# A change to a kernel

A Trainium2 kernel in raw Bass. Each change is traced through the code before it is run; then its result is given, and at the end why.

## The inputs

From the reference program:

~~~python
kernel_name = 'mk_decoder_preln_d1_seqx_r8_2adb53'
~~~

The reference program's inputs, by name, type and shape:

~~~text
x: float32 [32, 64, 512]
ctx_4096: float32 [32, 64, 512]
pos_BxS2: int32 [32, 64]
mask_BxSxS2_ik0: int32 [32, 64, 64]
L0_attn_in_proj_w: float32 [512, 2048]
L0_attn_conv_w: float32 [1024, 4]
L0_attn_conv_b: float32 [1024]
L0_attn_x_proj_w: float32 [64, 1024]
L0_attn_dt_proj_w: float32 [1024, 32]
L0_attn_dt_bias: float32 [1024]
L0_attn_A_log: float32 [1024, 16]
L0_attn_D_param: float32 [1024]
L0_attn_out_proj_w: float32 [512, 1024]
L0_attn_dt_ln_w: float32 [32]
L0_attn_B_ln_w: float32 [16]
L0_attn_C_ln_w: float32 [16]
L0_xattn_Wq: float32 [512, 4096]
L0_xattn_Wk: float32 [512, 1024]
L0_xattn_Wv: float32 [512, 1024]
L0_xattn_Wo: float32 [4096, 512]
L0_ffn_A_w: float32 [512, 512]
L0_ffn_B_w: float32 [512, 512]
L0_ffn_Wq_w: float32 [16, 512]
L0_ffn_keys: float32 [64, 16]
~~~

## The kernel

This version passes the check below. Parts that the changes do not touch are left out, as marked.

~~~python
from contextlib import ExitStack
import numpy as np
import concourse.bass as bass
from concourse import mybir
F32 = mybir.dt.float32
I32 = mybir.dt.int32
U32 = mybir.dt.uint32
BF16 = mybir.dt.bfloat16
F32R = mybir.dt.float32r
ALU = mybir.AluOpType
ACT = mybir.ActivationFunctionType
AX = mybir.AxisListType
P = 128
BATCH, SEQ, E = 32, 64, 512
NTOK = BATCH * SEQ
T = 512
NBLK = NTOK // T
TT = T // P
NB = T // SEQ
KE = E // P
DIN, NS, KC, R = 1024, 16, 4, 32
DT_TILES = DIN // P
SSM = R + 2 * NS
HEADS, KVH, D = 32, 8, 128
PAIRS = HEADS // 2
# ... lines 26 to 37 left out
        self.sem = ctx.enter_context(nc.semaphore(name))
        self.per = per
    def upto(self, block, index):
        return block * self.per + (index + 1 + LEAD)
class Chain:
    def __init__(self, eng, stage, block):
        self.eng, self.stage, self.block, self.n = eng, stage, block, 0
# ... lines 45 to 51 left out
def build(nc, a, out):
    ctx = ExitStack()
    with ctx:
# ... lines 55 to 84 left out
        qp = sb("qp", [P, NB, 2 * SEQ])
        qr = sb("qr", [P, 2, T])
# ... lines 87 to 89 left out
        pr = sb("pr", [P, NB, SEQ])
        pzsc = sb("pzsc", [P, 2, T])
        oT = sb("oT", [P, 2, T])
        cosT = sb("cosT", [P, T])
        sinT = sb("sinT", [P, T])
        mask = sb("mask", [P, NB, SEQ], I32)
# ... lines 96 to 124 left out
        sc = pzsc[:, 1, :].rearrange("p (b k) -> p b k", k=SEQ)
        turning = [(qp[:, :, :].rearrange("p b w -> p (b w)").rearrange("p (g t) -> p g t", t=T), qr[:, :, :]),
# ... lines 127 to 140 left out
        def tab(b, t):
            if b in (0, 3):
                two = (cosT[:, :], sinT[:, :]) if b == 0 else (
# ... lines 144 to 155 left out
        pq = pb("pq", [P, 2, 512])
        pk = pb("pk", [P, 2, 512])
        q2 = qr[:, :, :].rearrange("p h t -> p (h t)").rearrange("p (b q) -> p b q", q=2 * SEQ)
        def accs(n):
            return acc[:, n, :]
        def bank(n):
            return pq[:, n, :] if n < 2 else pk[:, n - 2, :]
        def silu_z(s):
            return sz[:, s, :] if s < 4 else xnT[:, s - 4, :]
        def decays(c):
            return (pq if c % 2 == 0 else pk)[:, :, :].rearrange("p d t -> p (d t)")
# ... lines 167 to 184 left out
        inputs = [x[:, :, :].rearrange("p a t -> p (a t)") for x in (qp, qr)]
        def stage(name, per):
            return Stage(nc, ctx, name, per)
# ... lines 188 to 223 left out
        ln1t = stage("ln1_transposed", KE)
        xnr = stage("xnT_ready", KE)
        inx = stage("in_proj_x", DT_TILES)
# ... lines 227 to 229 left out
        ssd = stage("ssm_done", 1)
        ssqd = stage("ssm_squared", 1)
        ssg = stage("ssm_mean_square", 1)
# ... lines 233 to 236 left out
        dtd = stage("dt_proj", DT_TILES)
# ... lines 238 to 246 left out
        dar = stage("decay_ready", NS * NCH)
        inr = stage("scan_input_ready", NS * NCH)
        scd = stage("scan_done", NS * NCH)
        hcd = stage("state_times_c", NS * NCH)
        s_pid = sem("pos_index_ready")
        kc1 = stage("pool_k_times_cos", KVH // 2)
        kc2 = stage("pool_k_times_sin", KVH // 2)
        kcd = stage("pool_k_turned", KVH // 2)
# ... lines 255 to 266 stand in the diff
        vrdy = stage("v_ready", KVH)
        sd = stage("scores_done", PAIRS)
        srd = stage("scores_read", PAIRS)
        scf = stage("scores_prefilled", 1)
        smx = stage("scores_max", PAIRS)
        exd = stage("exp_done", PAIRS)
        rcp = stage("sum_inverted", PAIRS)
        prdy = stage("probs_ready", PAIRS)
        ptd = stage("probs_transposed", PAIRS)
        ptr = stage("probsT_ready", PAIRS)
        pvd = stage("pv_done", PAIRS)
        ordy = stage("o_ready", PAIRS)
        wod = stage("wo_done", PAIRS)
        s_actl = sem("activations_lo")
        wqh = stage("wq_hi", PAIRS)
        wqs = stage("wq_split", PAIRS)
        woh = stage("wo_hi", PAIRS)
        wos = stage("wo_split", PAIRS)
        olo = stage("o_lo_ready", PAIRS)
# ... lines 286 to 289 left out
        ln3t = stage("ln3_transposed", KE)
        x3r = stage("x3T_ready", KE)
        rqd = stage("router_q", 1)
        rqr = stage("router_q_ready", 1)
        rsd = stage("router_scores", 1)
        rmd = stage("router_max", 1)
        rex = stage("router_exp", 1)
        awd = stage("a_proj", TT)
        zgd = stage("z_gated", TT)
        zgt = stage("z_transposed", KE)
# ... lines 300 to 318 left out
        def wa_base(i):
            if isinstance(i, int) and i == 0:
                return W_DT
            full = PAIRS + 2 * W_DT + W_KE
            return (i - 1) * full + (3 * W_DT - (W_DT if isinstance(i, int) and i == NBLK else 0))
        def wb_base(i):
            return 0 if isinstance(i, int) and i == 0 else (i - 1) * (PAIRS + W_DT + W_KE) + W_DT
        def wa_half(i):
            if isinstance(i, int):
                return wa_base(i) // 2
            return (i - 1) * ((PAIRS + 2 * W_DT + W_KE) // 2) + 3 * W_DT // 2
        def wb_half(i):
            return wb_base(i) // 2 if isinstance(i, int) else (i - 1) * ((PAIRS + W_DT + W_KE) // 2) + W_DT // 2
        def wa_places(mamba, attn, nxt):
            at_x = (PAIRS if attn else 0) + (W_DT if mamba else 0)
            return (2 if attn else 0), at_x, at_x + (W_DT if nxt else 0)
        def wb_places(mamba, attn):
            at_o = PAIRS if attn else 0
# ... lines 337 to 343 left out
        def lead(eng, *stages):
            for s in stages:
                eng.sem_inc(s.sem if isinstance(s, Stage) else s, LEAD)
# ... lines 347 to 361 left out
        def _(eng):
# ... lines 363 to 376 left out
            lead(eng, s_out)
# ... lines 378 to 387 left out
            def one(i, mamba, attn, nxt):
# ... lines 389 to 428 left out
                def load_tables(b):
                    for c, to in enumerate((cosT, sinT)):
# ... lines 431 to 451 left out
                def step(jj, p, tail):
                    if attn:
                        if not tail:
                            load_wa_j(i, z_uses + 2, jj, p, a["wq"][jj * 2 + (2 + p)])
                            if p == 0 and mamba:
                                eng.wait_ge(sd.sem, sd.upto(blk, 1) + jj * 2)
# ... lines 458 to 463 left out
                            elif mamba:
                                eng.wait_ge(vd.sem, vd.upto(blk, jj))
                                hold(eng)
                                eng.dma_start(wv[:, :, :], a["wv"][jj + 1]).then_inc(s_wv, 16)
                    if attn and not (tail and p == 1):
                        load_wb_j(i, jj, p + 1, a["wo"][jj * 2 + (1 + p)])
                    if mamba and not tail:
# ... lines 471 to 475 left out
                elif attn:
                    for jj in range(NS // 2):
                        for p in range(2):
                            step(jj, p, jj == NS // 2 - 1)
                        if jj < NS // 2 - 1:
                            if jj >= 1:
                                eng.wait_ge(pvd.sem, pvd.upto(blk, 2 * jj - 1))
# ... lines 483 to 493 left out
                if mamba:
                    if attn:
                        eng.wait_ge(q1r.sem, q1r.upto(blk, PAIRS - 1))
                        hold(eng)
                        eng.wait_ge(q2r.sem, q2r.upto(blk, PAIRS - 1))
# ... lines 499 to 507 left out
                if mamba:
# ... lines 509 to 514 left out
                    if nxt:
                        eng.wait_ge(vd.sem, vd.upto(i, -1))
# ... lines 517 to 519 left out
                    else:
                        eng.wait_ge(pvd.sem, pvd.upto(i, -1))
# ... lines 522 to 524 left out
                    for h in range(2):
                        eng.dma_start(mask[h * SEQ:(h + 1) * SEQ, :, :], a["mask"][i]).then_inc(s_mask, 16)
# ... lines 527 to 555 left out
        def _(eng):
            lead(eng, ln1r, ln2r, ln3r, wqh, wqs, woh, wos, kc1, kc2, kcd)
# ... lines 558 to 577 left out
            def one(i, mamba, attn, nxt):
                def split(raw, two, hi, both, value):
                    G.tensor_scalar(two[0], raw, 1.0, None, ALU.mult).then_inc(hi.sem, 1)
                    eng.wait_ge(hi.sem, value(hi))
                    G.tensor_tensor(two[1], raw, two[0].bitcast(F32), ALU.subtract).then_inc(both.sem, 1)
                def split_wq(jj, o):
                    p = o % 2
                    eng.wait_ge(s_wa[p], (wa_half(i) + (o // 2 + 1) + jj) * 16)
                    eng.wait_ge(qd.sem, qd.upto(i - 1, o - 2) + jj * 2)
# ... lines 587 to 590 left out
                def split_wo(jj, o):
                    p = o % 2
                    eng.wait_ge(s_wb[p], (wb_half(i) + (o // 2 + 1) + jj) * 16)
                    eng.wait_ge(wod.sem, wod.upto(i - 1, o - 2) + jj * 2)
# ... lines 595 to 598 left out
                def split_step(jj, p, tail):
                    if not tail:
                        split_wq(jj, p + 2)
                    if not (tail and p == 1):
# ... lines 603 to 615 left out
                def feed(jj, p, c, first):
# ... lines 617 to 624 left out
                    G.tensor_tensor(
                        inputs[c % 2].rearrange("p (d t) -> p d t", t=T), u[:, 2 * c:2 * c + 2, :],
                        bc[:, p, 0:1, :].to_broadcast([P, 2, T]), ALU.mult).then_inc(inr.sem, 1)
# ... lines 628 to 648 left out
                if not mamba:
                    for c in range(NCH):
                        eng.wait_ge(s_y[c], summed(i - 1, c, NS))
                    eng.wait_ge(zgt.sem, zgt.upto(i - 2, 0))
# ... lines 653 to 677 left out
                def turn_pair(m):
# ... lines 679 to 682 left out
                    G.tensor_tensor(raw, raw, cosT[:, :].unsqueeze(1).to_broadcast(two), ALU.mult).then_inc(kc1.sem, 1)
                    G.tensor_tensor(swp, swp, sinT[:, :].unsqueeze(1).to_broadcast(two), ALU.mult).then_inc(kc2.sem, 1)
# ... lines 685 to 690 left out
                    G.tensor_tensor(raw, raw, swp, ALU.subtract).then_inc(kcd.sem, 1)
# ... lines 692 to 694 left out
                if nxt:
                    if attn:
# ... lines 697 to 699 left out
                        eng.wait_ge(exd.sem, exd.upto(i - 1, PAIRS - 1))
                        hold(eng)
                        eng.wait_ge(pvd.sem, pvd.upto(i - 1, PAIRS - 1))
# ... lines 703 to 718 left out
        def _(eng):
            lead(eng, xnr, cv0, xcr, ssqd, ssr, dtv, spe, spl, dar, qrd, vrdy, y0r, scf, exd, ptr, ordy,
                 x3r, rqr, rex, zgr, szr, qTr)
            S = nc.scalar
            eng.wait_ge(s_const, 16 * 9)
            S.activation(aneg[:, :, :], aneg[:, :, :], ACT.Exp).then_inc(s_aneg, 1)
            def evacuate(to, banks, done, ready, b):
                for k in range(KE):
                    eng.wait_ge(done.sem, done.upto(b, k))
                    S.activation(to[:, k, :], banks(k), ACT.Copy).then_inc(ready.sem, 1)
            def convolve(b):
                for s in range(DT_TILES + 1):
                    if s < DT_TILES:
                        eng.wait_ge(inx.sem, inx.upto(b, s))
                        S.activation(xc[:, s, :], acc[:, s % 4, :], ACT.Identity, bias=chan[:, 0, s:s + 1],
                                     scale=cw[:, s, KC - 1:KC]).then_inc(cv0.sem, 1)
                    if s >= 1:
                        eng.wait_ge(cv.sem, cv.upto(b, s - 1))
                        S.activation(xc[:, s - 1, :], xc[:, s - 1, :], ACT.Silu).then_inc(xcr.sem, 1)
            evacuate(xnT, bank, ln1t, xnr, 0)
            convolve(0)
# ... lines 740 to 749 stand in the diff
                    S.activation(vt[:, :, :], pk[:, 1, :].rearrange("p (t d) -> p t d", d=D),
                                 ACT.Copy).then_inc(vrdy.sem, 1)
                def prefill():
                    eng.wait_ge(exd.sem, exd.upto(blk, -1))
                    if mamba:
                        eng.wait_ge(s_kst[1], blk * 32 + 32)
                    S.activation(sc[:, :, :], zeros[:, :].rearrange("p (b k) -> p b k", k=SEQ), ACT.Copy,
                                 bias=MASKED).then_inc(scf.sem, 1)
                def exps(jj, o):
                    eng.wait_ge(smx.sem, smx.upto(blk, o) + jj * 2)
                    for b in range(NB):
                        ins = S.activation(pr[:, b, :], sc[:, b, :], ACT.Exp, bias=mx[:, b:b + 1],
                                           accum_out=sm[:, b:b + 1])
                    ins.then_inc(exd.sem, 1)
                def normalise(jj, o):
                    eng.wait_ge(rcp.sem, rcp.upto(blk, o) + jj * 2)
                    for b in range(NB):
                        ins = S.activation(pr[:, b, :], pr[:, b, :], ACT.Copy, scale=sm[:, b:b + 1])
                    ins.then_inc(prdy.sem, 1)
                def evac_pt(jj, p):
                    eng.wait_ge(ptd.sem, ptd.upto(blk, p) + jj * 2)
                    eng.wait_ge(pvd.sem, pvd.upto(blk, p - 1) + jj * 2)
                    S.activation(pz[:, :, :], pk[:, p, :].rearrange("p (t r) -> p t r", r=P),
                                 ACT.Copy).then_inc(ptr.sem, 1)
                def evac_o(jj, p):
                    eng.wait_ge(pvd.sem, pvd.upto(blk, p) + jj * 2)
                    eng.wait_ge(wod.sem, wod.upto(blk, p - 1) + jj * 2)
                    o_ps = pk[:, :, :].rearrange("p b (t h q) -> p t b h q", h=2, q=SEQ)
                    to = oT if mamba else oT2[0]
                    for h in range(2):
                        ins = S.activation(to[:, h, :].rearrange("p (t b q) -> p t b q", b=2, q=SEQ),
                                           o_ps[:, :, :, h, :], ACT.Copy)
                    ins.then_inc(ordy.sem, 1)
                def decay(jj, p, c):
                    eng.wait_ge(scd.sem, scd.upto(i, NCH * p + c - 2) + jj * (2 * NCH))
                    for d in range(2):
                        s = 2 * c + d
                        to = (dA[:, c % 2, :] if attn else decays(c))[:, d * T:(d + 1) * T].rearrange(
                            "p (b t) -> p b t", t=SEQ)
                        ins = S.activation(to[:, :, 1:SEQ],
                                           dt[:, s, :].rearrange("p (b t) -> p b t", t=SEQ)[:, :, 1:SEQ],
                                           ACT.Exp, scale=aneg[:, s, bass.ds(jj * 2 + p, 1)])
                    ins.then_inc(dar.sem, 1)
                def step(jj, p, tail):
                    last = tail and p == 1
                    if attn:
                        evac_pt(jj, p)
# ... lines 797 to 807 stand in the diff
                    if not mamba and not tail:
                        swap_q(jj, p + 2)
                    if mamba and attn and not last:
                        normalise(jj, p + 1)
                    if mamba and attn and not tail and p == 1:
                        evac_v(jj + 1)
                if attn:
                    prefill()
                if mamba:
                    eng.wait_ge(ssd.sem, ssd.upto(i, 0))
                    S.activation(ssq[:, :], acc[0:SSM, 0, :], ACT.Square).then_inc(ssqd.sem, 1)
                    eng.wait_ge(ssv.sem, ssv.upto(i, 0))
                    S.activation(rms[:, :], rms[:, :], ACT.Sqrt).then_inc(ssr.sem, 1)
# ... lines 821 to 825 left out
                if mamba:
                    for s in range(DT_TILES):
                        eng.wait_ge(dtd.sem, dtd.upto(i, s))
                        S.activation(u[:, s, :], acc[:, s % 4, :], ACT.Abs, bias=chan[:, 1, s:s + 1])
                        if s == 0 and attn and (not isinstance(i, int) or i > 1):
                            eng.wait_ge(s_out, blk * 16 + LEAD)
                        S.activation(dt[:, s, :], acc[:, s % 4, :], ACT.Relu,
# ... lines 833 to 837 left out
                if mamba:
                    eng.wait_ge(dtv.sem, dtv.upto(i, DT_TILES - 1))
                    for c in range(NCH):
                        S.activation(u[:, 2 * c:2 * c + 2, :], u[:, 2 * c:2 * c + 2, :], ACT.Exp,
                                     scale=-1.0).then_inc(spe.sem, 1)
                    for c in range(NCH):
                        eng.wait_ge(spe.sem, spe.upto(i, c))
                        S.activation(hs[:, c, :], u[:, 2 * c:2 * c + 2, :].rearrange("p d t -> p (d t)"),
                                     ACT.Ln, bias=1.0).then_inc(spl.sem, 1)
                    eng.wait_ge(yr.sem, yr.upto(i, -1))
                    for s in range(4):
                        eng.wait_ge(inz.sem, inz.upto(i, s))
                        S.activation(silu_z(s), acc[:, s % 4, :], ACT.Silu).then_inc(szr.sem, 1)
                    for c in range(NCH):
# ... lines 852 to 856 left out
                        for d in (2 * c, 2 * c + 1):
                            ins = S.activation(xc[:, d, :], xc[:, d, :], ACT.Copy, scale=chan[:, 2, d:d + 1])
                        ins.then_inc(y0r.sem, 1)
                    eng.wait_ge(inz.sem, inz.upto(i, DT_TILES - 1))
                    for s in range(4, DT_TILES):
                        S.activation(silu_z(s), acc[:, s % 4, :], ACT.Silu).then_inc(szr.sem, 1)
                def read_unit(at, what, b, g):
# ... lines 864 to 867 left out
                    S.activation(early_to[at % 2][:, :], acc[:, 2 + at % 2, :], ACT.Copy,
# ... lines 869 to 888 left out
                def tail():
                    def copy_tile(to, done, ready, t):
                        eng.wait_ge(done.sem, done.upto(blk, t))
                        S.activation(to[:, :, t * P:(t + 1) * P], pk[:, t % 2, :].rearrange("p (k r) -> p k r", r=P),
                                     ACT.Copy).then_inc(ready.sem, 1)
                    def route_q(t):
                        eng.wait_ge(rqd.sem, rqd.upto(blk, t))
                        S.activation(k2T[0:RD, t * P:(t + 1) * P], pq[0:RD, 0, t * P:(t + 1) * P],
                                     ACT.Copy).then_inc(rqr.sem, 1)
                    def gate_exp(t):
                        eng.wait_ge(rmd.sem, rmd.upto(blk, t))
                        S.activation(gex(nxt)[:, t, :], pq[:, 1, t * EXPERTS:(t + 1) * EXPERTS], ACT.Exp,
                                     bias=negm[:, t:t + 1]).then_inc(rex.sem, 1)
                    copy_tile(x3T, ln3t, x3r, 0)
                    copy_tile(x3T, ln3t, x3r, 1)
                    for t in range(TT):
                        route_q(t)
                        if t + 2 < TT:
                            copy_tile(x3T, ln3t, x3r, t + 2)
                        gate_exp(t)
                    for t in range(TT):
                        copy_tile(zgT, zgt, zgr, t)
                if not mamba:
                    tail()
                    return
                if attn:
                    evacuate(x3T, lambda k: acc[:, k, :], ln3t, x3r, blk)
                if nxt:
                    eng.wait_ge(yr.sem, yr.upto(i, DT_TILES - 1))
                    evacuate(xnT, bank, ln1t, xnr, i + 1)
                if attn:
                    eng.wait_ge(rqd.sem, rqd.upto(blk, 0))
                    S.activation(rq(nxt), pq[0:RD, 0, :], ACT.Copy).then_inc(rqr.sem, 1)
                    eng.wait_ge(rmd.sem, rmd.upto(blk, 0))
                    for t in range(TT):
                        ins = S.activation(gex(nxt)[:, t, :], pq[:, 1, t * EXPERTS:(t + 1) * EXPERTS], ACT.Exp,
# ... lines 925 to 928 left out
                if attn:
                    evacuate(zgT, bank, zgt, zgr, blk)
# ... lines 931 to 936 left out
        def _(eng):
            lead(eng, ln1, ln1n, cv, ssv, ssi, sstr, spd, ur, inr, ch_n, ch_c, ch_f, scd, hcd, qt1, qt2, kt1, kt2, qrdy,
                 krdy, q1r, q2r, srd, smx, rcp, prdy, x2r, ln3, ln3n, rmd, zgd, outr, ch_a, yr, x1r,
# ... lines 940 to 943 left out
            V.tensor_scalar(aneg[:, :, :], aneg[:, :, :], -1.0, None, ALU.mult).then_inc(s_aneg, 1)
            def norm(ch, x, to, b, variance, rstd, done):
# ... lines 946 to 954 left out
                for t in range(TT):
                    V.tensor_scalar(to[:, t, :], x[:, t, :], mv[:, t, 0:1], rs[:, t:t + 1], ALU.subtract,
                                    ALU.mult).then_inc(done.sem, 1)
            def norm_in(b):
                ch = Chain(eng, ch_n, b)
                eng.wait_ge(s_x, b * 16 + 16)
                eng.wait_ge(ln1t.sem, ln1t.upto(b, -1))
                norm(ch, xm, xn1, b, ln1, ln1r, ln1n)
                ch.end()
            def convolve(b):
                ch = Chain(eng, ch_c, b)
                for s in range(DT_TILES):
                    eng.wait_ge(cv0.sem, cv0.upto(b, s))
                    x3 = acc[:, s % 4, :].rearrange("p (b t) -> p b t", t=SEQ)
                    y3 = xc[:, s, :].rearrange("p (b t) -> p b t", t=SEQ)
                    for d in range(1, KC):
                        ins = V.scalar_tensor_tensor(
                            out=y3[:, :, d:SEQ], in0=x3[:, :, 0:SEQ - d], scalar=cw[:, s, KC - 1 - d:KC - d],
                            in1=y3[:, :, d:SEQ], op0=ALU.mult, op1=ALU.add)
# ... lines 974 to 978 left out
            def ssm_rows(i):
                eng.wait_ge(ssg.sem, ssg.upto(i, 0))
# ... lines 981 to 984 left out
                V.scalar_tensor_tensor(out=ssmT[:, :], in0=acc[0:SSM, 0, :], scalar=lnw[:, 0:1], in1=rms[:, :],
                                       op0=ALU.mult, op1=ALU.mult).then_inc(sstr.sem, 1)
            def softplus(i, ch):
                for c in range(NCH):
# ... lines 989 to 991 left out
                    ch(V.tensor_scalar(v, e, 1.0, 1.0, ALU.add, ALU.subtract))
                    eng.wait_ge(spl.sem, spl.upto(i, c))
                    ch(V.scalar_tensor_tensor(out=l, in0=e, scalar=2.0 ** -24, in1=l, op0=ALU.is_gt,
                                              op1=ALU.mult))
                    ch.wait()
                    ch(V.tensor_tensor(e, e, v, ALU.subtract))
# ... lines 998 to 1002 left out
                    V.tensor_tensor(u[:, two, :], dt[:, two, :], xc[:, two, :], ALU.mult).then_inc(ur.sem, 1)
            def scan_input(i, jj, p, c):
                if not (isinstance(jj, int) and jj == 0 and p == 0):
                    eng.wait_ge(s_y[c], summed(i, c, p) + jj * 32)
                V.tensor_tensor(
                    hs[:, c, :].rearrange("p (d t) -> p d t", t=T), u[:, 2 * c:2 * c + 2, :],
                    bc[:, p, 0:1, :].to_broadcast([P, 2, T]), ALU.mult).then_inc(inr.sem, 1)
            def scan(i, jj, p, c):
# ... lines 1011 to 1013 left out
                V.tensor_tensor_scan(out=hs[:, c, :], data0=dA[:, c % 2, :], data1=hs[:, c, :], initial=0.0,
                                     op0=ALU.mult, op1=ALU.add).then_inc(scd.sem, 1)
            def times_c(i, jj, p, c):
                eng.wait_ge(scd.sem, scd.upto(i, NCH * p + c) + jj * (2 * NCH))
                h3 = hs[:, c, :].rearrange("p (d t) -> p d t", t=T)
                V.tensor_tensor(h3, h3, bc[:, p, 1:2, :].to_broadcast([P, 2, T]), ALU.mult).then_inc(hcd.sem, 1)
            def attention_of(blk, mamba):
                def rope(x, swapped, to, cos, sin, t1, t2, ready, at):
                    V.tensor_tensor(to, x, cos, ALU.mult).then_inc(t1.sem, 1)
                    V.tensor_tensor(swapped, swapped, sin, ALU.mult).then_inc(t2.sem, 1)
                    eng.wait_ge(t1.sem, at(t1))
                    eng.wait_ge(t2.sem, at(t2))
                    V.tensor_tensor(to, to, swapped, ALU.subtract).then_inc(ready.sem, 1)
                def rope_q(jj, o):
                    def seqs(x):
                        return x.rearrange("p h (b q) -> p h b q", q=SEQ)
                    def heads(x):
                        return x.rearrange("p b (h q) -> p h b q", h=2)
# ... lines 1032 to 1048 stand in the diff
                    eng.wait_ge(sd.sem, sd.upto(blk, -1) + g * 2)
                    rope(k1[:, :], kr[:, :], kT[:, :], cosT[:, :], sinT[:, :], kt1, kt2, krdy,
                         lambda s: s.upto(0, 0) + g)
                def mask_scores(jj, o):
                    eng.wait_ge(sd.sem, sd.upto(blk, o) + jj * 2)
                    eng.wait_ge(exd.sem, exd.upto(blk, o - 1) + jj * 2)
                    if isinstance(jj, int) and jj == 0 and o == 0:
                        eng.wait_ge(scf.sem, scf.upto(blk, 0))
                    hold(eng)
                    V.copy_predicated(sc[:, :, :], mask[:, :, :],
                                      pq[:, 0, :].rearrange("p (b k) -> p b k", k=SEQ)).then_inc(srd.sem, 1)
                def max_scores(jj, o):
                    eng.wait_ge(srd.sem, srd.upto(blk, o) + jj * 2)
                    V.tensor_reduce(mx[:, :], sc[:, :, :], AX.X, ALU.max, negate=True).then_inc(smx.sem, 1)
                def invert_sum(jj, o):
                    eng.wait_ge(exd.sem, exd.upto(blk, o) + jj * 2)
                    V.reciprocal(sm[:, :], sm[:, :]).then_inc(rcp.sem, 1)
                def probs(jj, o):
# ... lines 1067 to 1073 stand in the diff
            V.tensor_scalar(posf[:, 0, :], posi[:, :], 0.0, float(MAXPOS), ALU.is_lt, ALU.mult).then_inc(s_chp, 1)
            eng.wait_ge(s_chp, 1)
            V.tensor_tensor(posf[:, 1, :], posi[:, :], posf[:, 0, :], ALU.add).then_inc(s_chp, 1)
            eng.wait_ge(s_chp, 2)
# ... lines 1078 to 1084 stand in the diff
                        V.tensor_tensor(qT2[1][:, k, :], acc[:, k, :], qT2[0][:, k, :].bitcast(F32),
                                        ALU.subtract).then_inc(s_actl, 1)
                if mamba and not attn:
                    eng.wait_ge(xnr.sem, xnr.upto(0, KE - 1))
                    for x in (pq, pk):
                        V.memset(x[:, :, :].rearrange("p d (b t) -> p (d b) t", t=SEQ)[:, :, 0:1], 0.0).then_inc(
                            s_gap, 1)
                if mamba:
                    ch = Chain(eng, ch_f, i)
                    ssm_rows(i)
                if attn:
                    eng.wait_ge(s_mask, blk * 32 + 32)
# ... lines 1097 to 1106 stand in the diff
                    eng.wait_ge(y0r.sem, y0r.upto(i, NCH - 1))
                    hold(eng)
                def o_low(jj, p):
                    eng.wait_ge(ordy.sem, ordy.upto(blk, p) + jj * 2)
                    o_ps = pk[:, :, :].rearrange("p b (t h q) -> p t b h q", h=2, q=SEQ)
                    for h in range(2):
                        ins = V.tensor_tensor(
                            oT2[1][:, h, :].rearrange("p (t b q) -> p t b q", b=2, q=SEQ), o_ps[:, :, :, h, :],
                            oT2[0][:, h, :].bitcast(F32).rearrange("p (t b q) -> p t b q", b=2, q=SEQ), ALU.subtract)
                    ins.then_inc(olo.sem, 1)
                def step(jj, p, tail):
                    soft = attn and not (tail and p == 1)
# ... lines 1119 to 1122 left out
                        scan_input(i, jj, p, 0)
                        scan_input(i, jj, p, 1)
                        scan(i, jj, p, 0)
                        scan(i, jj, p, 1)
                        times_c(i, jj, p, 0)
                    if soft:
                        mask_scores(jj, p + 1)
                    if mamba:
# ... lines 1131 to 1138 stand in the diff
                        scan(i, jj, p, 2)
                        scan(i, jj, p, 3)
                    if mamba:
                        times_c(i, jj, p, 2)
                    if soft:
                        invert_sum(jj, p + 1)
                    if mamba:
# ... lines 1146 to 1155 stand in the diff
                        if c == 0:
                            eng.wait_ge(s_ysum, jj * 2 + p)
                        else:
                            eng.wait_ge(s_y[c], jj * 32 + 16 * p)
                    eng.wait_ge(inr.sem, inr.upto(0, k) + at)
                    eng.wait_ge(dar.sem, dar.upto(0, k) + at)
                    V.tensor_tensor_scan(out=hs[:, c, :], data0=decays(c), data1=inputs[c % 2], initial=0.0,
                                         op0=ALU.mult, op1=ALU.add).then_inc(scd.sem, 1)
# ... lines 1164 to 1175 left out
                if mamba:
                    eng.wait_ge(szr.sem, szr.upto(i, DT_TILES - 1))
                    for s in range(DT_TILES):
# ... lines 1179 to 1187 left out
                        V.tensor_tensor(xc[:, s, :], xc[:, s, :], silu_z(s), ALU.mult).then_inc(yr.sem, 1)
                def tail():
                    ct = Chain(eng, ch_a, blk)
                    def begin(t):
                        eng.wait_ge(otd.sem, otd.upto(0, t))
# ... lines 1193 to 1200 left out
                    def normed(t):
                        eng.wait_ge(ln3r.sem, ln3r.upto(blk, t))
                        V.tensor_scalar(xn[:, t, :], xa[:, t, :], mv[:, t, 0:1], rs[:, t:t + 1], ALU.subtract,
                                        ALU.mult).then_inc(ln3n.sem, 1)
                    def top_k(t):
                        eng.wait_ge(rsd.sem, rsd.upto(blk, t))
                        hold(eng)
                        raw = pq[:, 1, t * EXPERTS:(t + 1) * EXPERTS]
# ... lines 1209 to 1215 left out
                        V.tensor_scalar(negm[:, t:t + 1], top[:, t, 0:1], -1.0, None, ALU.mult).then_inc(rmd.sem, 1)
# ... lines 1217 to 1220 left out
                    def gated(t):
                        eng.wait_ge(rex.sem, rex.upto(blk, t))
                        ct(V.scalar_tensor_tensor(out=gate[:, t, :], in0=rsc[:, t, :], scalar=NEG, in1=gex(nxt)[:, t, :],
                                                  op0=ALU.is_equal, op1=ALU.mult))
# ... lines 1225 to 1229 left out
                        ct(V.tensor_scalar(gate[:, t, :], gate[:, t, :], gs[:, t:t + 1], SCALING, ALU.mult, ALU.mult))
                        ct.wait()
                        eng.wait_ge(awd.sem, awd.upto(blk, t))
                        V.tensor_tensor(zg[:, t, :].rearrange("p (e r) -> p e r", r=RANK),
                                        acc[:, t, :].rearrange("p (e r) -> p e r", r=RANK),
                                        gate[:, t, :].unsqueeze(2).to_broadcast([P, EXPERTS, RANK]),
                                        ALU.mult).then_inc(zgd.sem, 1)
# ... lines 1237 to 1249 left out
                if not mamba:
                    tail()
                    return
                if attn:
                    ca = Chain(eng, ch_a, blk)
                    eng.wait_ge(wod.sem, wod.upto(blk, PAIRS - 1))
# ... lines 1256 to 1271 left out
                if attn:
                    eng.wait_ge(rsd.sem, rsd.upto(blk, 0))
                    hold(eng)
                    for t in range(TT):
                        raw = pq[:, 1, t * EXPERTS:(t + 1) * EXPERTS]
# ... lines 1277 to 1287 left out
                    V.tensor_scalar(negm[:, :], top[:, :, 0], -1.0, None, ALU.mult).then_inc(rmd.sem, 1)
                    eng.wait_ge(rex.sem, rex.upto(blk, 0))
                    for t in range(TT):
                        ca(V.scalar_tensor_tensor(out=gate[:, t, :], in0=rsc[:, t, :], scalar=NEG,
                                                  in1=gex(nxt)[:, t, :], op0=ALU.is_equal, op1=ALU.mult))
# ... lines 1293 to 1297 left out
                    for t in range(TT):
                        ca(V.tensor_scalar(gate[:, t, :], gate[:, t, :], gs[:, t:t + 1], SCALING, ALU.mult,
                                           ALU.mult))
# ... lines 1301 to 1303 left out
                if attn:
                    for t in range(TT):
                        eng.wait_ge(awd.sem, awd.upto(blk, t))
                        V.tensor_tensor(zg[:, t, :].rearrange("p (e r) -> p e r", r=RANK),
                                        (bank(t) if nxt else acc[:, t, :]).rearrange("p (e r) -> p e r", r=RANK),
                                        gate[:, t, :].unsqueeze(2).to_broadcast([P, EXPERTS, RANK]),
                                        ALU.mult).then_inc(zgd.sem, 1)
                if attn:
                    for t in range(TT):
                        eng.wait_ge(bwd.sem, bwd.upto(blk, t))
                        ins = V.tensor_tensor(xn[:, t, :], xa[:, t, :], bank(t), ALU.add)
                    ins.then_inc(outr.sem, 1)
                    ca.end()
# ... lines 1317 to 1323 stand in the diff
            eng.wait_ge(s_init, 3)
            eng.wait_ge(s_const, 16 * 9)
            def turn(x, banks, normed, done, b):
                for k in range(KE):
                    for t in range(TT):
                        if k == 0:
                            eng.wait_ge(normed.sem, normed.upto(b, t))
                        ins = M.transpose(banks(k)[:, t * P:(t + 1) * P], x[:, t, k * P:(k + 1) * P], ident[:, :])
# ... lines 1332 to 1351 left out
            turn(xn1, bank, ln1n, ln1t, 0)
            eng.wait_ge(xnr.sem, xnr.upto(0, KE - 1))
            project_in(0, lambda n: eng.wait_ge(s_wa[n % 2], 16 * (n // 2 + 1)), accs, free_conv(0), inx)
            def one(i, mamba, attn, nxt):
# ... lines 1356 to 1364 left out
                evacuated, o_blk = (ordy, blk) if mamba else (olo, 0)
                def project_q(jj, o):
                    p = o % 2
                    if not mamba:
                        eng.wait_ge(wqs.sem, wqs.upto(0, o) + jj * 2)
                        for h in range(2):
                            for k in range(KE):
                                wcol = slice(k * 2 * P + h * P, k * 2 * P + (h + 1) * P)
# ... lines 1373 to 1379 stand in the diff
                    for h in range(2):
                        for k in range(KE):
                            ins = M.matmul(pq[:, h, :], wa4(p)[:, k, h * P:(h + 1) * P], qT[:, k, :],
                                           start=(k == 0), stop=(k == KE - 1))
                    ins.then_inc(qd.sem, 1)
                def free_wa(jj, o):
                    if not mamba:
                        return
                    eng.wait_ge(qd.sem, qd.upto(blk, o) + jj * 2)
                    eng.sem_inc(wad, 1)
                def project_v(g):
                    eng.wait_ge(s_wv, blk * (16 * KVH) + g * 16 + 16)
                    for t in range(TT):
                        for k in range(KE):
                            ins = M.matmul(pk[:, 1, t * D:(t + 1) * D], ctxT[:, k, t * P:(t + 1) * P],
                                           wv[:, k, :], start=(k == 0), stop=(k == KE - 1))
                    ins.then_inc(vd.sem, 1)
                def scores(jj, o):
                    if mamba:
                        eng.wait_ge(q1r.sem, q1r.upto(blk, o) + jj * 2)
                        eng.wait_ge(q2r.sem, q2r.upto(blk, o) + jj * 2)
# ... lines 1401 to 1407 stand in the diff
                        ins = M.matmul(pq[:, 0, seq], qp[:, b, :], kT[:, seq], start=True, stop=not mamba)
                        if mamba:
                            ins = M.matmul(pq[:, 0, seq], q2[:, b, :], k2T[:, seq], start=False, stop=True)
                    ins.then_inc(sd.sem, 1)
                def turn_probs(jj, p):
                    eng.wait_ge(prdy.sem, prdy.upto(blk, p) + jj * 2)
                    eng.wait_ge(evacuated.sem, evacuated.upto(o_blk, p - 1) + jj * 2)
                    flat = pr[:, :, :].rearrange("p b k -> p (b k)")
                    for t in range(TT):
                        ins = M.transpose(pk[:, p, t * P:(t + 1) * P], flat[:, t * P:(t + 1) * P], ident[:, :])
                    ins.then_inc(ptd.sem, 1)
                def values(jj, p):
# ... lines 1420 to 1425 left out
                    for t in range(TT):
                        for b in range(2):
                            rows = slice(b * SEQ, (b + 1) * SEQ)
                            ins = M.matmul(pk[:, b, t * P:(t + 1) * P], v[rows, t, :], pz[rows, t, :], start=True,
                                           stop=True)
                    ins.then_inc(pvd.sem, 1)
                def project_o(jj, o, half, stop):
                    if not mamba:
# ... lines 1434 to 1436 left out
                        for t in (2 * half, 2 * half + 1):
# ... lines 1438 to 1442 left out
                            if stop:
                                ins.then_inc(otd.sem, 1)
                        if half == 1 and not stop:
                            ins.then_inc(wod.sem, 1)
# ... lines 1447 to 1454 left out
                    if half == 1:
                        ins.then_inc(wod.sem, 1)
                def free_wb(jj, o):
                    if not mamba:
                        return
                    eng.wait_ge(wod.sem, wod.upto(blk, o) + jj * 2)
                    eng.sem_inc(wbd, 1)
                def step(jj, p, tail, first=False):
                    last = tail and p == 1
# ... lines 1464 to 1476 left out
                    if not tail:
# ... lines 1478 to 1487 left out
                if mamba:
# ... lines 1489 to 1493 left out
                    ins.then_inc(ssd.sem, 1)
                if attn:
                    eng.wait_ge(outr.sem, outr.upto(blk, -1))
                if mamba:
                    eng.wait_ge(ssqd.sem, ssqd.upto(i, 0))
                    hold(eng)
                    M.matmul(acc[0:SSM, 1, :], grp[:, :], ssq[:, :], start=True, stop=True).then_inc(ssg.sem, 1)
# ... lines 1501 to 1509 left out
                if mamba:
                    eng.wait_ge(sstr.sem, sstr.upto(i, 0))
                    for s in range(DT_TILES):
                        if s >= 4:
                            eng.wait_ge(dtv.sem, dtv.upto(i, s - 4))
                        M.matmul(acc[:, s % 4, :], dtw[:, s * P:(s + 1) * P], ssmT[0:R, :], start=True,
                                 stop=True).then_inc(dtd.sem, 1)
# ... lines 1517 to 1582 left out
                if mamba:
                    if attn:
                        eng.wait_ge(ordy.sem, ordy.upto(blk, PAIRS - 1))
# ... lines 1586 to 1596 left out
                def tail():
                    def turn_x3(t):
# ... lines 1599 to 1603 left out
                        ins.then_inc(ln3t.sem, 1)
                    def route_q(t):
                        eng.wait_ge(x3r.sem, x3r.upto(blk, t))
                        for k in range(KE):
                            ins = M.matmul(pq[0:RD, 0, t * P:(t + 1) * P], rqw[:, k, :], x3T[:, k, t * P:(t + 1) * P],
                                           start=(k == 0), stop=(k == KE - 1))
                        ins.then_inc(rqd.sem, 1)
                    def project_a(t):
# ... lines 1612 to 1614 left out
                        ins.then_inc(awd.sem, 1)
                    def route_scores(t):
# ... lines 1617 to 1619 left out
                        M.matmul(pq[:, 1, t * EXPERTS:(t + 1) * EXPERTS], k2T[0:RD, t * P:(t + 1) * P], rkw[:, :],
                                 start=True, stop=True).then_inc(rsd.sem, 1)
                    def turn_z(t):
# ... lines 1623 to 1627 left out
                        ins.then_inc(zgt.sem, 1)
# ... lines 1629 to 1651 left out
                if not mamba:
                    tail()
                    return
                if attn:
                    turn(xn, accs, ln3n, ln3t, blk)
                if mamba:
                    eng.wait_ge(x1r.sem, x1r.upto(i, TT - 1))
                if nxt:
                    turn(xn1, bank, ln1n, ln1t, i + 1)
                    eng.wait_ge(xnr.sem, xnr.upto(i + 1, KE - 1))
                if attn:
                    eng.wait_ge(x3r.sem, x3r.upto(blk, KE - 1))
                    for k in range(KE):
                        ins = M.matmul(pq[0:RD, 0, :], rqw[:, k, :], x3T[:, k, :], start=(k == 0),
                                       stop=(k == KE - 1))
                    ins.then_inc(rqd.sem, 1)
                    eng.wait_ge(rqr.sem, rqr.upto(blk, 0))
                    for t in range(TT):
                        ins = M.matmul(pq[:, 1, t * EXPERTS:(t + 1) * EXPERTS], rq(nxt)[:, t * P:(t + 1) * P],
                                       rkw[:, :], start=True, stop=True)
                    ins.then_inc(rsd.sem, 1)
                if nxt:
                    if not attn:
                        eng.wait_ge(szr.sem, szr.upto(i, DT_TILES - 1))
                    project_in(i + 1, lambda n: use_wa(at_x + n), accs, free_conv(i + 1), inx)
                if attn:
                    if nxt:
                        eng.wait_ge(rex.sem, rex.upto(blk, 0))
                    for k in range(KE):
                        if k % 2 == 0:
                            use_wa(at_a + k // 2)
                        for t in range(TT):
                            ins = M.matmul(bank(t) if nxt else acc[:, t, :], x3T[:, k, t * P:(t + 1) * P],
                                           wb2_of_wa(k // 2)[:, k % 2, :], start=(k == 0), stop=(k == KE - 1))
                            if k == KE - 1:
                                ins.then_inc(awd.sem, 1)
                        if k % 2 == 1:
                            eng.drain().then_inc(wad, 1)
                    turn(zg, bank, zgd, zgt, blk)
# ... lines 1691 to 1709 left out
def _tables():
# ... lines 1711 to 1713 left out
    c, s = np.cos(f), np.sin(f)
# ... lines 1715 to 1717 left out
    for at, size in ((0, R), (R, NS), (R + NS, NS)):
        g[at:at + size, at:at + size] = 1.0 / size
    return g
def kernel(**inputs):
# ... lines 1722 to 1729 left out
    arrays = {
# ... lines 1731 to 1733 left out
        "mask": _KC(w["mask_BxSxS2_ik0"].reshape(NBLK, NB, SEQ, SEQ).transpose(0, 2, 1, 3)),
# ... lines 1735 to 1759 left out
    return r.results[0]["out"].reshape(BATCH, SEQ, E)
~~~

## The check

Each version is built for the chip and then run in the instruction-level simulator with its race detector on. The run must end, and the outputs must be finite and agree with the reference within bounds. A version can fail by a data race, a semaphore race, a deadlock, NaN or inf, wrong values, a read of memory that it has not written, or a refusal by the build. The simulator fills memory that was never written with NaN and refuses most reads of bytes that still belong to an earlier tile.

## Change 1, to the kernel above

~~~diff
--- before.py
+++ after.py
@@ -255,12 +255,13 @@
         otd = stage("tail_o_done", TT)
         qd = stage("q_done", PAIRS)
         vd = stage("v_done", KVH)
-        qrd = stage("q_swapped", PAIRS)
-        qt1 = stage("q_times_cos", PAIRS)
-        qt2 = stage("q_times_sin", PAIRS)
+        q0d = stage("q_first_head_done", PAIRS)
+        qrd = stage("q_swapped", 2 * PAIRS)
+        qt1 = stage("q_times_cos", 2 * PAIRS)
+        qt2 = stage("q_times_sin", 2 * PAIRS)
         kt1 = stage("k_times_cos", KVH)
         kt2 = stage("k_times_sin", KVH)
-        qrdy = stage("q_ready", PAIRS)
+        qrdy = stage("q_ready", 2 * PAIRS)
         q1r = stage("q_cos_ready", PAIRS)
         q2r = stage("q_sin_ready", PAIRS)
         krdy = stage("k_ready", KVH)
@@ -740,10 +741,15 @@
             def one(i, mamba, attn, nxt):
                 blk = i - 1
                 def swap_q(jj, o):
-                    eng.wait_ge(qd.sem, qd.upto(blk, o) + jj * 2)
-                    eng.wait_ge(qrdy.sem, qrdy.upto(0, o - 1) + jj * 2)
-                    S.activation(qr[0:64, :, :], pq[64:128, :, :], ACT.Copy)
-                    S.activation(qr[64:128, :, :], pq[0:64, :, :], ACT.Copy).then_inc(qrd.sem, 1)
+                    eng.wait_ge(q0d.sem, q0d.upto(0, o) + jj * 2)
+                    for h in range(2):
+                        if h == 1:
+                            eng.wait_ge(qd.sem, qd.upto(blk, o) + jj * 2)
+                        else:
+                            eng.wait_ge(qt1.sem, qt1.upto(0, 2 * o) + jj * 4)
+                        eng.wait_ge(qrdy.sem, qrdy.upto(0, 2 * (o - 1) + h) + jj * 4)
+                        S.activation(qr[0:64, h, :], pq[64:128, h, :], ACT.Copy)
+                        S.activation(qr[64:128, h, :], pq[0:64, h, :], ACT.Copy).then_inc(qrd.sem, 1)
                 def evac_v(g):
                     eng.wait_ge(vd.sem, vd.upto(blk, 0) + g)
                     eng.wait_ge(pvd.sem, pvd.upto(blk, -1) + g * 2)
@@ -797,11 +803,13 @@
                     if mamba:
                         decay(jj, p, 2)
                         decay(jj, p, 3)
+                    if not mamba:
+                        evac_o(jj, p)
                     if attn and not last:
                         exps(jj, p + 1)
                     if mamba and not last:
                         decay(jj, p + 1, 0)
-                    if attn:
+                    if mamba and attn:
                         evac_o(jj, p)
                     if mamba and not last:
                         decay(jj, p + 1, 1)
@@ -1032,17 +1040,29 @@
                     two = [P, 2, T]
                     cos = seqs(cosT[:, :].unsqueeze(1).to_broadcast(two))
                     sin = seqs(sinT[:, :].unsqueeze(1).to_broadcast(two))
-                    if mamba:
-                        eng.wait_ge(qd.sem, qd.upto(blk, o) + jj * 2)
+                    eng.wait_ge(qd.sem, qd.upto(blk, o) + jj * 2)
+                    eng.wait_ge(sd.sem, sd.upto(blk, o - 1) + jj * 2)
+                    V.tensor_tensor(heads(qp[:, :, :]), seqs(pq[:, :, :]), cos, ALU.mult).then_inc(q1r.sem, 1)
+                    V.tensor_tensor(heads(q2), seqs(pq[:, :, :]), sin, ALU.mult).then_inc(q2r.sem, 1)
+                def head_of(x, h):
+                    return x[:, h, :].rearrange("p (b q) -> p b q", q=SEQ)
+                def turned_head(h):
+                    return qp[:, :, h * SEQ:(h + 1) * SEQ]
+                def q_cos(jj, o, h):
+                    if h == 0:
+                        eng.wait_ge(q0d.sem, q0d.upto(0, o) + jj * 2)
                     else:
-                        eng.wait_ge(qrd.sem, qrd.upto(0, o) + jj * 2)
+                        eng.wait_ge(qrd.sem, qrd.upto(0, 2 * o + 1) + jj * 4)
                     eng.wait_ge(sd.sem, sd.upto(blk, o - 1) + jj * 2)
-                    if mamba:
-                        V.tensor_tensor(heads(qp[:, :, :]), seqs(pq[:, :, :]), cos, ALU.mult).then_inc(q1r.sem, 1)
-                        V.tensor_tensor(heads(q2), seqs(pq[:, :, :]), sin, ALU.mult).then_inc(q2r.sem, 1)
-                    else:
-                        rope(seqs(pq[:, :, :]), seqs(qr[:, :, :]), heads(qp[:, :, :]), cos, sin, qt1, qt2, qrdy,
-                             lambda s: s.upto(0, o) + jj * 2)
+                    V.tensor_tensor(turned_head(h), head_of(pq, h), cosT[:, :].rearrange("p (b q) -> p b q", q=SEQ),
+                                    ALU.mult).then_inc(qt1.sem, 1)
+                def q_sin(jj, o, h):
+                    at = 2 * o + h
+                    eng.wait_ge(qrd.sem, qrd.upto(0, at) + jj * 4)
+                    V.tensor_tensor(qr[:, h, :], qr[:, h, :], sinT[:, :], ALU.mult).then_inc(qt2.sem, 1)
+                    eng.wait_ge(qt1.sem, qt1.upto(0, at) + jj * 4)
+                    eng.wait_ge(qt2.sem, qt2.upto(0, at) + jj * 4)
+                    V.tensor_tensor(turned_head(h), turned_head(h), head_of(qr, h), ALU.subtract).then_inc(qrdy.sem, 1)
                 def rope_k(g):
                     eng.wait_ge(s_k1, blk * (16 * KVH) + g * 16 + 16)
                     eng.wait_ge(s_kr, blk * (32 * KVH) + g * 32 + 32)
@@ -1067,7 +1087,7 @@
                     eng.wait_ge(rcp.sem, rcp.upto(blk, o) + jj * 2)
                     V.tensor_tensor(pr[:, :, :], pr[:, :, :], sm[:, :].unsqueeze(2).to_broadcast([P, NB, SEQ]),
                                     ALU.mult).then_inc(prdy.sem, 1)
-                return rope_q, rope_k, mask_scores, max_scores, invert_sum, probs
+                return rope_q, q_cos, q_sin, rope_k, mask_scores, max_scores, invert_sum, probs
             norm_in(0)
             convolve(0)
             eng.wait_ge(s_pos, 16 * NBLK)
@@ -1078,7 +1098,8 @@
             V.tensor_scalar(posu[:, :], posf[:, 1, :], 0.0, float(MAXPOS - 1), ALU.max, ALU.min).then_inc(s_pid, 1)
             def one(i, mamba, attn, nxt):
                 blk = i - 1
-                rope_q, rope_k, mask_scores, max_scores, invert_sum, probs = attention_of(blk, mamba)
+                rope_q, q_cos, q_sin, rope_k, mask_scores, max_scores, invert_sum, probs = attention_of(
+                    blk, mamba)
                 if not mamba:
                     for k in range(KE):
                         eng.wait_ge(qTr.sem, qTr.upto(blk, k))
@@ -1097,10 +1118,20 @@
                     eng.wait_ge(s_cs, blk * 32 + 32)
                     if not mamba:
                         rope_k(0)
-                    rope_q(0, 0)
+                    if mamba:
+                        rope_q(0, 0)
+                    else:
+                        for h in range(2):
+                            q_cos(0, 0, h)
+                            q_sin(0, 0, h)
                     for part in (mask_scores, max_scores, invert_sum, probs):
                         part(0, 0)
-                    rope_q(0, 1)
+                    if mamba:
+                        rope_q(0, 1)
+                    else:
+                        for h in range(2):
+                            q_cos(0, 1, h)
+                            q_sin(0, 1, h)
                 if mamba:
                     softplus(i, ch)
                     ch.end()
@@ -1131,8 +1162,10 @@
                         times_c(i, jj, p, 1)
                     if soft:
                         max_scores(jj, p + 1)
-                    if not mamba and not tail and p == 0:
-                        rope_k(jj + 1)
+                    if not mamba:
+                        o_low(jj, p)
+                        if not tail:
+                            q_cos(jj, p + 2, 0)
                     if mamba:
                         scan_input(i, jj, p, 2)
                         scan_input(i, jj, p, 3)
@@ -1146,10 +1179,14 @@
                         times_c(i, jj, p, 3)
                     if soft and not mamba:
                         probs(jj, p + 1)
-                    if not mamba:
-                        o_low(jj, p)
-                    if attn and not tail:
+                    if mamba and attn and not tail:
                         rope_q(jj, p + 2)
+                    if not mamba and not tail:
+                        q_sin(jj, p + 2, 0)
+                        q_cos(jj, p + 2, 1)
+                        q_sin(jj, p + 2, 1)
+                        if p == 0:
+                            rope_k(jj + 1)
                 def scan_alone(jj, p, c):
                     at, k = jj * (2 * NCH), NCH * p + c
                     if not (isinstance(jj, int) and jj == 0 and p == 0):
@@ -1317,7 +1354,7 @@
             iterations(eng, one)
         @block.tensor
         def _(eng):
-            lead(eng, ln1t, inx, ssd, ssg, dtd, otd, qd, vd, sd, ptd, pvd, wod, ln3t, rqd, rsd, awd, zgt,
+            lead(eng, ln1t, inx, ssd, ssg, dtd, otd, qd, q0d, vd, sd, ptd, pvd, wod, ln3t, rqd, rsd, awd, zgt,
                  bwd, inz, opd, ln2t, wad, wbd)
             M = nc.tensor
             eng.wait_ge(s_ident, 2)
@@ -1373,7 +1410,7 @@
                                 for n, (a_w, a_x) in enumerate(PASSES):
                                     ins = M.matmul(pq[:, h, :], wq2[p][a_w][:, wcol], qT2[a_x][:, k, :],
                                                    start=(k == 0 and n == 0), stop=(k == KE - 1 and n == 2))
-                        ins.then_inc(qd.sem, 1)
+                            ins.then_inc((qd if h else q0d).sem, 1)
                         return
                     z_loads = W_DT // 2 if o >= 2 else 0
                     eng.wait_ge(s_wa[p], (wa_half(i) + (o // 2 + 1 + z_loads) + jj) * 16)
@@ -1401,7 +1438,7 @@
                         eng.wait_ge(s_k1, blk * (16 * KVH) + (o // 2 + 1) * 16 + jj * 16)
                         eng.wait_ge(s_kr, blk * (32 * KVH) + (o // 2 + 1) * 32 + jj * 32)
                     else:
-                        eng.wait_ge(qrdy.sem, qrdy.upto(0, o) + jj * 2)
+                        eng.wait_ge(qrdy.sem, qrdy.upto(0, 2 * o + 1) + jj * 4)
                         eng.wait_ge(krdy.sem, krdy.upto(0, o // 2) + jj)
                     for b in range(NB):
                         seq = slice(b * SEQ, (b + 1) * SEQ)
~~~

### Trace

**Step 1. The hunks in order.**
- Stages: `q0d` is new (per PAIRS=16). `qrd`, `qt1`, `qt2` and `qrdy` go to per 32.
- ACT `swap_q`: split by head, with waits on q0d, qt1, qd and qrdy. It reads pq bank h and writes `qr[:, h, :]`.
- ACT step: without mamba, `evac_o` moves before `exps`.
- DVE `rope_q`: keeps only the mamba form. `q_cos` and `q_sin` are new, working on `qp` halves, `qr` halves and pq banks.
- DVE return tuple, unpacking and prologue: the new pieces are called per head.
- DVE step: `o_low` moves up, `q_cos(p+2, 0)` follows it, the other q pieces go to the end, and `rope_k` goes last.
- PE: `q0d` joins `lead`. `project_q` increments once per head. `scores` waits on qrdy index 2o+1.

**Step 2. Counts.** `upto(0, n)` is n+1+LEAD. Let O = 2jj+o be the absolute pair.
- `q_cos` increments qt1 once per head. O=0 gives LEAD+1 and +2, O=1 gives +3 and +4, and O=2 (jj=0, o=2) starts at +5.
- `q_sin` waits `qt1.upto(0, 2*o+h) + jj*4`: for O=2, h=0 that is LEAD+5. For jj=3, o=3, h=1 (O=9) it is 7+1+12 = LEAD+20, and 2·10 increments exist by then. The last, jj=6, o=3, h=1 (O=15), gives 8+24 = LEAD+32, the total.
- qt2, qrd and qrdy follow the same count. q0d has one increment per pair: `upto(0, o) + jj*2`.
- `swap_q(0, 0)` waits `qrdy.upto(0, -2)` = LEAD-1 and then `upto(0, -1)` = LEAD. `lead` supplies both if LEAD ≥ 1, and `decay` already uses index -2.
- qd still gets one increment per pair, at h=1 through `(qd if h else q0d)`. `split_wq`, which waits on qd, therefore still sees both heads read.

**Step 3. Are the old users of the widened stages all converted?** In mamba blocks `rope_q` increments only q1r and q2r, so qt1, qt2, qrd and qrdy move only in the last block. That suits base block 0. The printed users are `swap_q`, `q_cos`, `q_sin` and `scores`, all converted. PE step lines 1464 to 1487 are left out and cannot be checked.

**Step 4. Can ACT and DVE read pq bank 0 together?** `q_cos(…, 0)` reads `pq[:, 0]` after q0d. `swap_q` h=0 reads the same bank only after `eng.wait_ge(qt1.sem, qt1.upto(0, 2 * o) + jj * 4)`, the increment of exactly that multiply. For bank 1, ACT reads first after qd, and `q_cos(…, 1)` waits for qrd index 2o+1, the second head's swap. The two readers alternate. The Trainium skill's PSUM page says even two reads in one bank and quadrant collide; these waits keep them apart.

**Step 5. Can PE collide with a reader?** During `q_cos(…, 0)` and swap h=0, PE writes `pq[:, 1, :]`, which is another bank. The next PE write to bank 0 is `scores(O)`, which waits for qrdy 2O+1. That increment follows `q_cos` h=1, which follows swap h=1, so all four reads are over. `project_q(O+1)` then needs `scores(O)` masked. That wait is in the unprinted part; srd does not change its meaning. Bank 1's last readers were also finished before qrdy 2O+1.

**Step 6. SBUF hazards.**
- `qr[:, 0]`: overwritten by swap h=0 after qrdy 2(O-1), the subtract that last read it. Head 1 waits for 2(O-1)+1.
- The two half-partition activations carry one increment, on the second. ScalarE is strict FIFO, and the form was there before.
- The `qr` multiply waits for qrd at its head. The subtract waits for both qt1 and qt2, which covers same-engine read-after-write.
- `qp` half h: both `q_cos` calls wait for `sd` of O-1, so the previous scores have read qp.
- First swap of the last block: block 3's scores read `q2`, an alias of qr. q0d comes from PE after those matmuls, which complete in program order, so the later position is safe.

**Step 7. Shapes and operands.** `turned_head(h)` is [128, 8, 64] in a row of 8×128. `head_of(pq, h)` splits 512 into 8×64, and cosT splits likewise. The old `heads` view put h at the same 64-column place. In `q_cos` one input is in PSUM and one in SBUF; in `q_sin` both are in SBUF starting at partition 0. The output is the same F32 qp that `scores` reads.

**Step 8. Does moving `evac_o` close a cycle?** ACT at step p is now evac_pt(p), evac_o(p), exps(p+1), swap(p+2). evac_o(p) needs pvd(p), which comes from PE using ptr(p), already produced, and wod(p-1), which needs olo(p-1) from the previous step. Neither needs exps(p+1); its product feeds `turn_probs(p+1)` through prdy. For smx(p+1), DVE runs mask and max first, and mask needs exd(p), from the previous ACT step.

**Step 9. Does the early `q_cos` block DVE for ever?** DVE is mask(p+1), max(p+1), o_low(p), q_cos(p+2, 0), invert, probs(p+1), q_sin 0, q_cos 1, q_sin 1, rope_k.
- q_cos(p+2, 0) needs q0d(p+2): the split weights (Pool, qd(p)) and presumably srd(p+1), issued already.
- If PE places `project_q(p+2)` after work on olo(p), o_low precedes q_cos, so that also resolves.
- A cycle would need PE to wait for prdy(p+1) before `project_q(p+2)`; the visible `turn_probs(jj, p)` uses p.
- swap(p+2) waits qt1, which DVE issues before invert, and exps(p+1) precedes the swap. No cycle here.

**Step 10. The prologue.** DVE runs pair 0, then invert and probs (needs exd(0)), then q_cos(0, 1, 0). ACT's `swap_q(0, 1)` now waits qt1 of pair 1. If ACT called it before `exps(0, 0)`, ACT and DVE would block each other. ACT lines 821 to 825 are left out. The printed step keeps exps before swap. Nothing printed shows the bad order.

**Step 11. `rope_k` moved last.** Its `sd.upto(blk, -1) + g*2` with g=jj+1 means scores through pair 2jj+1, done before mask in step p=0. Its consumer, scores of pair 2jj+2, belongs to p=1. kT is written after its last reader and before its next.

**Step 12. `o_low` moved.** It waits ordy(p), after evac_o has read pk, so DVE and ACT do not share the bank. evac_o waited for wod(p-1), so oT2[1] is free. PE's `turn_probs` waits for olo before writing pk again, and ACT's next pk read follows that. `o_low` still runs on the last step too.

**Step 13. Leads.** q0d is in the tensor engine's lead, qrd is in ACT's, and qt1, qt2 and qrdy are in DVE's. One semaphore is added; the total cannot be formed.

**Step 14. Weighing.** No printed line gives a fault. The riskiest new access is the pair of reads of pq bank 0 by DVE and ACT, closed by the qt1 wait in `swap_q`. The remaining doubt is a hang from unprinted issue order in the prologue or the PE step. A pass is forecast.

Verdict before the run: it passes the check (chance of passing: 83 in 100).

### Result

The version passed the check. It also gave the right result on a Trainium2 chip.

## Why change 1 passed

A near version failed with a data race:

~~~text
PsumBankConflict: PSUM bank conflict (core 0): DVE READ(pq) and the earlier Activation READ(pq) both use PSUM bank 4, partitions 64-95, and nothing orders them: the earlier instruction is Activation instruction #1829 and engine DVE is only synchronized with Activation instructions through #1827.
Prior Instruction I-3403 : ACT Activation wait:S[q_ready]>=7 out=[dt.float32@qr_set:[[1024, 64], [1, 512]]] in=[dt.float32@pq_set+65536:[[1024, 64], [1, 512]], 0, 1, 0] func=ActivationFunctionType.Copy 
[cut]
~~~

From that version to this one:

~~~diff
--- before.py
+++ after.py
@@ -746,4 +746,6 @@
                         if h == 1:
                             eng.wait_ge(qd.sem, qd.upto(blk, o) + jj * 2)
+                        else:
+                            eng.wait_ge(qt1.sem, qt1.upto(0, 2 * o) + jj * 4)
                         eng.wait_ge(qrdy.sem, qrdy.upto(0, 2 * (o - 1) + h) + jj * 4)
                         S.activation(qr[0:64, h, :], pq[64:128, h, :], ACT.Copy)
@@ -1048,5 +1050,8 @@
                     return qp[:, :, h * SEQ:(h + 1) * SEQ]
                 def q_cos(jj, o, h):
-                    eng.wait_ge((qd if h else q0d).sem, (qd.upto(blk, o) if h else q0d.upto(0, o)) + jj * 2)
+                    if h == 0:
+                        eng.wait_ge(q0d.sem, q0d.upto(0, o) + jj * 2)
+                    else:
+                        eng.wait_ge(qrd.sem, qrd.upto(0, 2 * o + 1) + jj * 4)
                     eng.wait_ge(sd.sem, sd.upto(blk, o - 1) + jj * 2)
                     V.tensor_tensor(turned_head(h), head_of(pq, h), cosT[:, :].rearrange("p (b q) -> p b q", q=SEQ),
~~~

The easiest place to break is `pq` bank by bank. DVE's `q_cos` and ACT's `swap_q` both read each head straight after PE fills it. The original `rope_q` was safe because its non-mamba branch waited on `qrd` before DVE touched `pq`.

The new code must order each head. For head 0, DVE goes first, and ACT waits on `eng.wait_ge(qt1.sem, qt1.upto(0, 2 * o) + jj * 4)`, the exact increment of that multiply. For head 1, ACT goes first, and DVE waits on `eng.wait_ge(qrd.sem, qrd.upto(0, 2 * o + 1) + jj * 4)`. `scores` waits for `qrdy` index `2 * o + 1` before PE rewrites bank 0.

The near version lacks both waits: for the current pair's head each engine waited only for PE, and ACT's `qrdy` wait covers only the pair before. Its message names ACT reading `pq_set+65536` for 512 columns from partition 64, the first activation of head 0, against a DVE read of `pq`, bank 4, partitions 64-95. The DVE instruction is cut off; it is likely `q_cos` with h=0. The head 1 pair stood equally open but is not named.

The deciding rule is in the message and in the Trainium skill's PSUM page: two engines on one bank and quadrant collide, reads against reads included. The page adds that the chip raises an error and readers mostly get wrong data.

The trace in hindsight. The forecast was right, and step 4 decided it: it found the two readers and both closing waits, the same two lines that the near version lacks. Recounted values hold in step 2 (LEAD+5, LEAD+20, LEAD+32) and step 11 (scores through pair 2jj+1).

Step 6 has one false detail: "block 3's scores read `q2`". The last attention block has blk=3 and is without mamba; the last scores to read `q2` are those of blk=2. Its ordering conclusion stands.

Steps 3, 5, 9 and 10 rested partly on left-out lines, step 9 with "presumably". The pass settles the doubts about a hang in the prologue or the PE step, about unconverted users, and about the semaphore total.

To carry over. When a PSUM tile's release is split so that two engines can each start reading a bank as soon as PE fills it, check for every bank that one reader waits on the other's completion, since waits on the PE producer alone leave a read-read bank conflict.
